# Transformer layer: causal grouped attention, layer norms, and a quantized gated MLP

A Trainium2 kernel in raw Bass, and a series of changes to it. Each change is traced through the code, then its result is given.

The attention part runs 16 turns, one per batch and key-value head, of 32 cells each; a cell is one 128-row query block of one head. In step c the Tensor engine computes scores into `sps[c % 2]`, the Vector engine masks them and takes the row extremum, and the Scalar engine applies `exp`. The reciprocal and normalisation follow two steps later, and the transposes with their high/low split three steps later. A `Plan` spreads the remaining products (queries, values, output projections) over the steps and assigns them PSUM banks. Each engine walks the same step list in its own job order, and counting semaphores order the four-slot rings `sc`, `nmax`, `rsum`, `rinv`, the two `tps` buffers and the four `pt` units.

## The inputs

The reference program's inputs, by name, type and shape:

~~~text
L0_attn_hidden_states: float32 [2, 1024, 512]
L0_attn_Wq: float32 [4096, 512]
L0_attn_Wkr: float32 [512, 512]
L0_attn_Wdk: float32 [512, 512]
L0_attn_Wupk: float32 [512, 512]
L0_attn_Wupv: float32 [1024, 512]
L0_attn_Wo: float32 [512, 4096]
L0_ffn_w1: int32 [5504, 64]
L0_ffn_s1: float32 [11008]
L0_ffn_w2: int32 [5504, 64]
L0_ffn_s2: float32 [11008]
L0_ffn_w3: int32 [5504, 64]
L0_ffn_s3: float32 [11008]
~~~

## The kernel

This version passes the check below. Parts that the changes do not touch are left out, as marked.

~~~python
from contextlib import ExitStack
import numpy as np
import concourse.bass as bass
from concourse import mybir
F32 = mybir.dt.float32
F32R = mybir.dt.float32r
BF16 = mybir.dt.bfloat16
I32 = mybir.dt.int32
ALU = mybir.AluOpType
ACT = mybir.ActivationFunctionType
B, S, D = 2, 1024, 512
HEADS, KV, HD = 32, 8, 128
GQ = HEADS // KV
GROUPS = B * KV
C = 512
F = 1376
P = 128
DC = D // P
TB = 512
NBLK = B * S // TB
QT = S // P
FT = (F + P - 1) // P
HI, LO = 0, 1
PASSES = ((HI, HI), (HI, LO), (LO, HI))
SCALE = float(1.0 / np.sqrt(np.float32(HD)))
MASKED = -1.0e30
EPS = 1e-5
CELLS = QT * GQ
LAG = 3
S_RING = 4
PT_UNITS = 4
UNITS = 12
def pieces(c):
    i = c // GQ
    first = c if i < 4 else 16 + 2 * (c - 16)
    out = [(first, 0, min(4, i + 1))]
    if i >= 4:
        out.append((first + 1, 4, i - 3))
    return out
PIECES = 48
def unit_of(i, j0):
    return i if i < 4 else 4 + 2 * (i - 4) + j0 // 4
UNIT_TILE = [0, 1, 2, 3, 4, 4, 5, 5, 6, 6, 7, 7]
FILL = [('pv', 6, -1, 0), ('wo', 5, -1, 1), ('q1', 0, 0, 2), ('pv', 7, -1, 3), ('wo', 6, -1, 5),
        ('wo', 7, -1, 9), ('q1', 1, 0, 0), ('pv', 0, 0, 9), ('q1', 2, 0, 0), ('pv', 1, 0, 8), ('q1', 3, 0, 3),
        ('wo', 0, 0, 14), ('wo', 1, 0, 14), ('pv', 2, 0, 16), ('pv', 3, 0, 20), ('wo', 2, 0, 20),
        ('q0', 0, 1, 20), ('wo', 3, 0, 20), ('q0', 1, 1, 20), ('pv', 4, 0, 22), ('q0', 2, 1, 22),
        ('wo', 4, 0, 21), ('pv', 5, 0, 25), ('q0', 3, 1, 27)]
ROOM = [29, 8, 9, 6, 5, 8, 12, 11, 10, 9, 7, 8, 8, 8, 9, 8, 9, 9, 11, 12, 8, 12, 12, 9, 13, 10, 12, 11, 13, 13,
        11, 7]
V_LATE = 3
FILL_FIRST = [('va', 3, 0, 0), ('va', 4, 0, 0), ('va', 5, 0, 2), ('q1', 0, 0, 4), ('va', 6, 0, 5),
              ('va', 7, 0, 6)] + FILL[6:]
ROOM_FIRST = [12, 8, 7, 7, 7, 7, 7, 7, 7, 4, 3] + ROOM[11:]
def part_of(step):
    return (step >= LAG) + (step >= 16) + (step >= 24)
ACT_ORDER = (("take", 0, "q", "normalise", 1, "exp", "weights"),
             ("take", "q", "normalise", 0, "exp", 1, "weights"),
             ("take", "normalise", 0, "exp", "weights", 1, "q"),
             ("take", "normalise", 0, "exp", "weights", 1, "q"))
DVE_ORDER = (("q", "max", "take", 0, 1),
             ("q", "max", "take", 0, 1),
             ("take", "q", "max", 0, 1),
             ("take", "max", "q", 0, 1))
PE_ORDER = (("scores", "fill", "fill", 0, "fill", 1),
            ("fill", "scores", 0, "fill", "fill", 1),
            ("scores", "fill", 0, "fill", 1, "fill"),
            ("scores", "fill", 0, "fill", 1, "fill"))
SHARES = ((1,), (0, 1), (1, 1.25, 1))
def products(kind, a):
    return 3 * (a + 1) if kind == "pv" else 12
class Plan:
    def __init__(self, fill, room):
        self.fill, self.room = fill, room
        self.bank = self.banks()
        self.spread = self.spread_out()
        self.done_at = {n: s for s in range(CELLS) for n, _a, b in self.spread[s] if b == products(*fill[n][:2])}
    def banks(self):
        here, turn = [], 0
        for kind, a, _g, _s in self.fill:
            here.append(2 + a if kind == "pv" and a < 2 else turn)
            turn ^= here[-1] < 2
        assert turn == 0
        return here
    def bank_done(self, done, n):
        return next((done[m] for m in range(n - 1, -1, -1) if self.bank[m] == self.bank[n]), None)
    def done_of(self, done, kind, a):
        return next((s for n, s in done.items() if self.fill[n][:2] == (kind, a)), None)
    def spread_out(self):
        fill = self.fill
        steps, n, at, done = [[] for _ in range(CELLS)], 0, 0, {}
        for s in range(CELLS):
            room = self.room[s] if s < CELLS - 1 else 10 ** 6
            while n < len(fill) and fill[n][3] <= s and room:
                kind, a, _g, _s = fill[n]
                if at == 0 and (self.bank_done(done, n) == s or kind == "wo" and self.done_of(done, "pv", a) == s):
                    break
                take = min(room, products(kind, a) - at)
                steps[s].append((n, at, at + take))
                room, at = room - take, at + take
                if at == products(kind, a):
                    done[n] = s
                    n, at = n + 1, 0
        assert n == len(fill)
        return steps
LOOP = Plan(FILL, ROOM)
FIRST = Plan(FILL_FIRST, ROOM_FIRST)
DONE_AT = LOOP.done_at
def plan_of(turn):
    return FIRST if turn == "first" else LOOP
def last_jobs(plan):
    return [(plan.bank[n], plan.fill[n][:3], s, plan.fill[n][3]) for n, s in plan.done_at.items() if s >= 12]
assert last_jobs(FIRST) == last_jobs(LOOP) and len(FILL) % 2 == len(FILL_FIRST) % 2 == 0
def cut(parts, weights):
    total, shares = sum(b - a for _n, a, b in parts), []
    ends = [round(total * sum(weights[:k]) / sum(weights)) for k in range(len(weights) + 1)]
    for lo, hi in zip(ends, ends[1:]):
        at, share = 0, []
        for place, a, b in parts:
            x, y = max(lo, at), min(hi, at + b - a)
            if x < y:
                share.append((place, a + x - at, a + y - at))
            at += b - a
        shares.append(share)
    return shares
def valid(n, turn):
    g = plan_of(turn).fill[n][2]
    return {"first": True, "loop": True, "last": g <= 0, "end": g < 0}[turn]
BEFORE = {"first": None, "loop": "loop", "last": "loop", "end": "last"}
def finished(step, turn, ago):
    s, shift = step - ago, 0
    if s < 0:
        turn = BEFORE[turn]
        if turn is None:
            return []
        s, shift = s + CELLS, -1
    if s >= CELLS:
        return []
    plan = plan_of(turn)
    return [(plan.bank[n], plan.fill[n][0], plan.fill[n][1], plan.fill[n][2] + shift)
            for n in sorted(plan.done_at) if plan.done_at[n] == s and valid(n, turn)]
def bank_before(n, turn):
    shift, bank = 0, plan_of(turn).bank[n]
    while True:
        n -= 1
        if n < 0:
            turn = BEFORE[turn]
            if turn is None:
                return None
            n, shift = len(plan_of(turn).fill) - 1, shift - 1
        if plan_of(turn).bank[n] == bank and valid(n, turn):
            return plan_of(turn).fill[n][0], plan_of(turn).fill[n][1], plan_of(turn).fill[n][2] + shift
def program(nc, x, xT, wqT, wkrT, wdkT, wupkT, wupvT, woT, w13p, s13p, w2p, s2p, cosT, sinT, shifts, out):
    xs_d = nc.dram_tensor("xs_d", [NBLK, P, 2, DC, TB], F32).ap()
    k_d = nc.dram_tensor("k_d", [GROUPS // 4, 4, P, 2, S], F32).ap()
    v_d = nc.dram_tensor("v_d", [GROUPS, P, QT, 2, HD], F32).ap()
    y_d = nc.dram_tensor("y_d", [B, QT, P, D], F32).ap()
    x1_d = nc.dram_tensor("x1_d", [NBLK, 4, P, D], F32).ap()
    layer(nc, x, xT, wqT, wkrT, wdkT, wupkT, wupvT, woT, w13p, s13p, w2p, s2p, cosT, sinT, shifts,
          xs_d, k_d, v_d, y_d, x1_d, out)
def words(ap):
    return ap.bitcast(F32)
def three_pass(nc, out, pairs, first=0, end=None):
    every = [(lhsT(a), rhs(b)) for lhsT, rhs in pairs for a, b in PASSES]
    for n in range(first, len(every) if end is None else end):
        ins = nc.tensor.matmul(out, *every[n], start=(n == 0), stop=(n == len(every) - 1))
    return ins
class LayerNorm:
# ... lines 169 to 176 left out
    def tile_statistics(self, g, tiles):
        for t in tiles:
            self.nc.vector.bn_stats(self.stats[:, t], self.tile(t)).then_inc(self.st, 1)
# ... lines 180 to 189 left out
    def statistics(self, dve, g):
        self.tile_statistics(g, range(4))
        self.variance(dve, g)
    def square_root(self, act, g):
        act.wait_ge(self.asked, g + 1)
        self.nc.scalar.activation(self.sd[:], self.var[:], ACT.Sqrt).then_inc(self.sqrt_done, 1)
    def reciprocal_root(self, dve, g):
        nc, var, sd, rs, tmp = self.nc, self.var[:], self.sd[:], self.rs[:], self.tmp[:]
        dve.wait_ge(self.asked, g + 1)
        dve.wait_ge(self.sqrt_done, g + 1)
        nc.vector.reciprocal(rs, sd).then_inc(self.link, 1)
        dve.wait_ge(self.link, 5 * g + 1)
        nc.vector.tensor_tensor(tmp, rs, rs, ALU.mult).then_inc(self.link, 1)
# ... lines 203 to 209 left out
    def scale_tiles(self, tiles):
        for t in tiles:
            self.nc.vector.tensor_scalar(self.tile(t), self.tile(t), self.mv[:, t, 0:1], self.rs[:, t:t + 1],
                                         ALU.subtract, ALU.mult).then_inc(self.done, 1)
    def normalise(self, dve, g):
        self.reciprocal_root(dve, g)
        self.scale_tiles(range(4))
def layer(nc, x, xT, wqT, wkrT, wdkT, wupkT, wupvT, woT, w13p, s13p, w2p, s2p, cosT, sinT, shifts,
          xs_d, k_d, v_d, y_d, x1_d, out):
    with ExitStack() as ctx:
        base = 32 * ((nc.sbuf_base + 31) // 32)
        K = 1024
        def at(offset, name, shape, dt):
            return nc.alloc_sbuf_tensor_at(name, shape, dt, offset=base + offset)
        def sem(name):
            return ctx.enter_context(nc.semaphore(name))
# ... lines 226 to 233 left out
        a_rt = at(124 * K, "a_rt", [P, 4, TB], F32)
        a_cosk = at(132 * K, "a_cos", [P, S], F32)
        a_sink = at(136 * K, "a_sin", [P, S], F32)
        a_wupv0 = at(140 * K, "a_wupv0", [P, 2, DC, 512], F32R)
        a_wupv1 = [at(156 * K, "a_wupv1_hi", [P, DC, 512], F32R), at(172 * K, "a_wupv1_lo", [P, DC, 512], F32R)]
        a_vs = at(164 * K, "a_vs", [P, 2, 4, 2, HD], F32R)
        a_cs = at(180 * K, "a_cs", [P, 2, DC, TB], F32R)
        a_later = at(76 * K, "a_later", [P, 2, DC, 512], F32)
        a_zero = at(180 * K, "a_zero", [P, 512], F32)
        kt = at(0, "b_kt", [P, 2, S], F32R)
        vt = at(8 * K, "b_vt", [P, QT, 2, HD], F32R)
        cosq = at(16 * K, "b_cos", [P, S], F32)
        sinq = at(20 * K, "b_sin", [P, S], F32)
        wq = at(24 * K, "b_wq", [P, GQ, 2, DC, HD], F32R)
        sc = at(40 * K, "b_sc", [P, S_RING, S], F32)
        sw = at(56 * K, "b_sw", [P, TB], F32)
        qf = at(58 * K, "b_qf", [P, TB], F32)
        qs = at(60 * K, "b_qs", [P, 2, GQ, 2, TB], F32R)
        xs = at(92 * K, "b_xs", [P, 2, DC, TB], F32R)
        pt = at(108 * K, "b_pt", [P, PT_UNITS, 2, 4, GQ * P], F32R)
        ot = at(172 * K, "b_ot", [P, 2, 2, GQ * P], F32R)
        wo = at(180 * K, "b_wo", [P, GQ, 2, D], F32R)
        wraw = at(196 * K, "b_wraw", [P, 2, 512], F32)
        ys = at(200 * K, "b_ys", [P, 2, D], F32)
        mask = at(204 * K, "b_mask", [P, S], BF16)
        ident = at(206 * K, "b_ident", [P, P], F32)
        spare = at(206 * K + 512, "b_spare", [P, 2], F32)
        a_nop = at(206 * K + 544, "a_nop", [P, 2], F32)
        nmax = at(206 * K + 576, "b_nmax", [P, S_RING], F32)
        rsum = at(206 * K + 608, "b_rsum", [P, S_RING], F32)
        rinv = at(206 * K + 640, "b_rinv", [P, S_RING], F32)
        sps = [ctx.enter_context(nc.psum_tensor(f"b_sps{i}", [P, S], F32)) for i in range(2)]
        tps = [ctx.enter_context(nc.psum_tensor(f"b_tps{i}", [P, 4, P], F32)) for i in range(2)]
        bank = [ctx.enter_context(nc.psum_tensor(f"b_ps{i}", [P, 512], F32)) for i in range(2)]
        a_bank = [sps[0][:, 0:TB], sps[0][:, TB:2 * TB], sps[1][:, 0:TB], sps[1][:, TB:2 * TB],
                  tps[0][:].rearrange("p j q -> p (j q)")]
        a_RING = len(a_bank)
        banks = [bank[0][:], bank[1][:], sps[0][:, TB:2 * TB], sps[1][:, TB:2 * TB]]
        a_first_in = [(sem(f"a_x0_in{k}"), sem(f"a_wdk_in{k}")) for k in range(DC)]
        a_first_hi, a_first_lo = sem("a_first_hi"), sem("a_first_lo")
        a_wkr_in = [sem(f"a_wkr_in{k}") for k in range(DC)]
        a_wkr_hi, a_wkr_lo = sem("a_wkr_hi"), [sem("a_wkr_lo0"), sem("a_wkr_lo1")]
        a_w_in = [sem(f"a_w_in{n}") for n in range(3)]
        a_zeroed = sem("a_zeroed")
        WARM = 12
# ... lines 279 to 305 left out
        LATE = [(wupkT, a_later[:, 0], lambda p: a_wupk[:, p]),
                (wupvT[:, :, 0:512], a_later[:, 1], lambda p: a_wupv0[:, p]),
                (wupvT[:, :, 512:1024], a_raw[:, 0], lambda p: a_wupv1[p][:])]
        CG, RG, NG, VG, GROUPS_A = 0, 4, 8, 12, 20
        END = NBLK - 1
        def a_count(t, g):
            return GROUPS_A * t + g + 1
        LAST = GROUPS - 1
        WPG = 8
        def thru(c):
            return pieces(c)[-1][0] + 1 if c >= 0 else pieces(c + CELLS)[-1][0] + 1 - PIECES
        def cell_at(step, it, turn):
            if step >= 0:
                return (it, step) if turn != "end" and step < CELLS else None
            return (it - 1, step + CELLS) if turn != "first" else None
        def scores_width(i):
            w = P * (i + 1)
            return [(0, max(w, 256))] if w <= 512 else [(0, w // 2), (w // 2, w)]
        def both_banks(ps, i):
            w = P * (i + 1)
            return ps[:, 0:w] if w <= 512 else ps[:, :].rearrange("p (b n) -> p b n", b=2)[:, :, 0:w // 2]
        def like_banks(ap, i):
            return ap if i < 4 else ap.rearrange("p (b n) -> p b n", b=2)
        def steps_of(turn):
            return range(CELLS) if turn != "end" else range(max(DONE_AT[n] for n in DONE_AT if FILL[n][2] < 0) + 3)
        def turns(engine, turn_of):
            turn_of(0, "first")
            with engine.Fori(1, LAST) as it:
                turn_of(it, "loop")
            turn_of(LAST, "last")
            turn_of(GROUPS, "end")
        WO_SPLIT = [DONE_AT[next(n for n, f in enumerate(FILL) if f[:2] == ("wo", 7))] + 1 + h for h in range(GQ)]
        WQ_SPLIT = [max(DONE_AT[n] for n, f in enumerate(FILL) if f[:2] == ("q1", 3)) + 1 + h for h in range(GQ)]
        WO_LOADS = [s - 4 for s in WO_SPLIT]
        WQ_LOADS = [max(WO_SPLIT[2 + h % 2] + 1, s - 4) if h < 2 else WQ_SPLIT[h - 2] + 1
# ... lines 341 to 348 left out
        UP_AT = (24, 32, 40, 48, 8, 108, 116, 124, 132, 156, 180)
        DOWN_AT = ((72, 74), (196, 198), (88, 90), (164, 166), (168, 170), (172, 174), (176, 178), (186, 188),
# ... lines 351 to 357 left out
        def c_xs(n):
            return c_xs_all[:, n % 2, 0:2 * DC * TB].rearrange("p (l k t) -> p l k t", l=2, k=DC)
# ... lines 360 to 371 left out
        LOADS = 5
        EARLY = 3
        C_TILES = 4
        WO7 = min(n for n in range(CELLS) if any(LOOP.fill[k][:2] == ("wo", 7) for k, _a, _b in LOOP.spread[n]))
        UPS = [("f", f) for f in range(FT)]
        TURN = [("t", (0, 1)), ("t", (2,)), ("t", (3,))]
        ITEMS = {"first": UPS[:10] + TURN[:1] + UPS[10:] + TURN[1:],
                 "next": UPS[:6] + [i for pair in zip(TURN, UPS[6:9]) for i in pair] + UPS[9:],
                 "last": UPS}
        NORM = {"first": (6, 7, 8), "next": (2, 2, 3), "last": (FT, FT, FT)}
        PER = len(ITEMS["next"])
        def before(n, index):
            return PER * n + index
        def bank_pair(place, tiles):
            return c_ab[ITEMS[place].index(("t", tiles)) % 2]
        def width(f):
            return min(P, F - f * P)
        def reuse(f):
            return 1 if f == 0 else 2
        def up_views(m, f, p):
            n = width(f)
            return c_up[f][:, p, m], c_sl[f % 2][:, m, 0:DC * n].rearrange("p (k c) -> p k c", k=DC)
# ... lines 394 to 396 left out
        def split_views(m, f, p):
            return up_views(m, f, p) if m < 2 else down_views(f, p)
# ... lines 399 to 415 left out
            def a_store_x(t):
                sp.dma_start(xs_d[t], words(a_xs[:, t % 2])).then_inc(a_xs_out, 16)
# ... lines 418 to 450 left out
            def load_v(it):
                sp.dma_start(words(vt[:]), v_d[it]).then_inc(v_in, 16)
            def load_xs(it, blk):
                sp.dma_start(words(xs[:]), xs_d[(it // KV) * 2 + blk]).then_inc(xs_in, 16)
# ... lines 455 to 460 left out
            def c_load_y(n):
                sp.dma_start(c_yb[:], blocks_of_y[n].rearrange("i p d -> p i d")).then_inc(c_y_in, 16)
# ... lines 463 to 465 left out
            def c_next_y(n):
                sp.wait_ge(c_x1_out, 16 * n)
                c_load_y(n)
            def c_load_x1(n):
                sp.dma_start(c_x1[:], x1_d[n].rearrange("i p d -> p i d")).then_inc(c_x1_in, 16)
# ... lines 471 to 494 left out
            def turn_of(it, turn):
                for step in steps_of(turn):
                    if turn == "last" and step == 17:
                        sp.wait_ge(add_done, 8 * GROUPS + ADD0)
                        c_load_y(0)
                        sp.wait_ge(s_done, CELLS * LAST + 16)
                        c_weights(0)
                    if turn == "end" and step == 0:
                        sp.wait_ge(s_done, CELLS * GROUPS)
                        c_weights(1)
                    if turn == "end" and step == 5:
                        c_weights(2)
                    if step == 0 and turn in ("loop", "last"):
                        sp.wait_ge(s_done, CELLS * it)
                        load_k(it)
                    for _bk, kind, a, g in finished(step, turn, 1):
                        if kind == "q0" and a == 3:
                            sp.wait_ge(q_mm, 8 * (it + g) + 4)
                            load_xs(it + g, 1)
                        if kind == "q1" and a == 3 and turn != "last":
                            sp.wait_ge(q_mm, 8 * (it + g) + 8)
                            load_xs(it + g + 1, 0)
                        if kind == "pv" and a == 7 and turn != "end":
                            sp.wait_ge(pv_done, QT * (it + g + 1) + PV0)
                            load_v(it + g + 1)
                    for _bk, kind, a, g in finished(step, turn, 2):
                        if kind == "va":
                            a_store_v(END, a)
                        if kind == "wo":
                            store_y(it + g, a)
                            if a + 2 < QT:
                                load_y(it + g, a + 2)
                            elif turn != "end":
                                load_y(it + g + 1, a + 2 - QT)
                    if turn != "end" and step in WO_LOADS:
                        load_wo(it, WO_LOADS.index(step))
                    if turn in ("first", "loop") and step in WQ_LOADS:
                        load_wq(it + 1, WQ_LOADS.index(step))
# ... lines 533 to 593 left out
        def _(pool):
# ... lines 595 to 599 left out
            nc.gpsimd.memset(mask[:], 0.0).then_inc(masked, 1)
            nc.gpsimd.memset(ident[:], 0.0).then_inc(masked, 1)
            pool.wait_ge(masked, 2)
            nc.gpsimd.affine_select(out=mask[:, S - P:S], in_=mask[:, S - P:S], compare_op=ALU.is_ge, fill=MASKED,
# ... lines 604 to 628 left out
            def turn_of(it, turn):
                for step in steps_of(turn):
                    for _bk, kind, h, g in finished(step, turn, 2):
                        if kind in ("q0", "q1"):
                            split_q(it + g, int(kind == "q1"), h)
                    for _bk, kind, h, g in finished(step, turn, 1):
                        if kind in ("q0", "q1"):
                            times_sin(it + g, int(kind == "q1"), h)
                    if turn != "end" and step in WO_SPLIT:
                        split_wo(it, WO_SPLIT.index(step))
                    if turn in ("first", "loop") and step in WQ_SPLIT:
                        split_wq(it + 1, WQ_SPLIT.index(step))
# ... lines 641 to 662 left out
        def _(act):
# ... lines 664 to 708 left out
            def a_v_hi(t, n, ps):
                act.wait_ge(a_mm, a_count(t, VG + n) + a_MM0)
                act.wait_ge(a_v_out[n % 2], 16 * (4 * t + n // 2) + a_OUT0)
                nc.scalar.activation(a_vs[:, n % 2, :, HI, :], ps.rearrange("p (g d) -> p g d", g=4),
                                     ACT.Copy).then_inc(a_part_hi, 1)
            def a_block_of(t, first):
                a_c_hi(t)
                if first:
# ... lines 717 to 771 left out
            def hi_ot(it, i, bk):
                act.wait_ge(pv_done, QT * it + i + 1 + PV0)
                act.wait_ge(wo_done, QT * it + i - 1 + WO0)
                nc.scalar.activation(ot[:, i % 2, HI], banks[bk], ACT.Copy).then_inc(ot_hi, 1)
            def take(bk, kind, it, a):
                if kind in ("q0", "q1"):
                    swap_q(it, int(kind == "q1"), a, bk)
# ... lines 779 to 830 left out
            def turn_of(it, turn):
                for step in steps_of(turn):
                    for job in ACT_ORDER[part_of(step)]:
                        if job == "take":
                            for bk, kind, a, g in finished(step, turn, 1):
                                take(bk, kind, it + g, a)
                        elif job == "normalise":
                            if cell := cell_at(step - 2, it, turn):
                                normalise(*cell)
                        elif job == "exp":
                            if cell := cell_at(step, it, turn):
                                exp(*cell)
                        elif job == "q":
                            for _bk, kind, a, g in finished(step, turn, 2):
                                if kind in ("q0", "q1"):
                                    hi_q(it + g, int(kind == "q1"), a)
                        elif job == "weights":
                            if turn != "end" and step in WO_SPLIT:
                                hi_wo(it, WO_SPLIT.index(step))
                            if turn in ("first", "loop") and step in WQ_SPLIT:
                                hi_wq(it + 1, WQ_SPLIT.index(step))
                        elif cell := cell_at(step - LAG, it, turn):
                            hi_pt(*cell, job)
                    if turn == "last" and step == CELLS - 1:
                        norm1.square_root(act, 0)
                        c_weights_hi(0, (0, 1))
                    if turn == "end" and step == 2:
                        c_weights_hi(0, (2,))
                    if turn == "end" and step == C_TILES - 1:
                        c_weights_hi(1, (0, 1))
                    if turn == "end" and step == C_TILES:
                        for t in range(4):
                            c_tile_hi(t)
                    if turn == "end" and step == WO7 - 1:
                        c_weights_hi(1, (2,))
                    if turn == "end" and step == WO7:
                        c_weights_hi(2)
# ... lines 868 to 892 left out
        def _(dve):
# ... lines 894 to 956 left out
            def scores_there(it, c):
                dve.wait_ge(s_done, CELLS * it + c + 1)
                dve.wait_ge(t_done, PIECES * it + thru(c - S_RING) + TD0)
            def mask_max(it, c):
                i, slot = c // GQ, c % S_RING
                w = P * (i + 1)
                nc.vector.tensor_tensor_reduce(out=like_banks(sc[:, slot, 0:w], i), in0=both_banks(sps[c % 2], i),
                                               in1=like_banks(mask[:, S - w:S], i),
                                               scale=-SCALE, scalar=3.0e38, op0=ALU.add, op1=ALU.min,
                                               accum_out=nmax[:, slot:slot + 1]).then_inc(sc_done, 1)
            def reciprocal(it, c):
                slot = c % S_RING
                dve.wait_ge(exp_done, CELLS * it + c + 1)
                nc.vector.reciprocal(rinv[:, slot:slot + 1], rsum[:, slot:slot + 1]).then_inc(rinv_done, 1)
            def lo_pt(it, c, which):
                i, h = c // GQ, c % GQ
# ... lines 973 to 984 left out
            def add_y(it, i, bk):
                dve.wait_ge(wo_done, QT * it + i + 1 + WO0)
                dve.wait_ge(y_in[i % 2], 16 * (4 * it + i // 2 + 1))
                nc.vector.tensor_tensor(ys[:, i % 2], banks[bk], ys[:, i % 2], ALU.add).then_inc(y_added, 1)
            def take(bk, kind, it, a):
                if kind in ("q0", "q1"):
                    cos_q(it, int(kind == "q1"), a, bk)
# ... lines 992 to 1000 left out
            def c_unpack(f, parts):
                n, b = width(f), f % 2
                down = c_pk[b][0:n, 2].rearrange("p (c m) -> p c m", c=4)
                for part in parts:
                    if part == 0:
                        dve.wait_ge(c_pk_in[b], 16 * LOADS * (f // 2 + 1))
                        for m in range(2):
                            v = c_pk[b][:, m, 0:DC * n]
                            nc.vector.tensor_scalar(v, v, c_sh[:, 0, 0:1], c_sh[:, 0, 1:2], ALU.logical_shift_left,
                                                    ALU.arith_shift_right).then_inc(c_shifted, 1)
                    elif part in (1, 2):
                        dve.wait_ge(c_shifted, 4 * f + part)
                        c_multiply(f, part - 1, P, DC * n)
                    elif part == 3:
                        nc.vector.tensor_tensor(down, down, c_sh[0:n, 1:5, 0:1].broadcast_to((n, 4, P)),
                                                ALU.logical_shift_left).then_inc(c_shifted, 1)
                    elif part == 4:
                        dve.wait_ge(c_shifted, 4 * f + 3)
                        nc.vector.tensor_tensor(down, down, c_sh[0:n, 1:5, 1:2].broadcast_to((n, 4, P)),
                                                ALU.arith_shift_right).then_inc(c_shifted, 1)
                    else:
                        dve.wait_ge(c_shifted, 4 * f + 4)
                        c_multiply(f, 2, n, D)
# ... lines 1024 to 1028 left out
            def c_transposed_lo(n, place, tiles):
                for j, t in enumerate(tiles):
                    dve.wait_ge(c_t_hi, 4 * n + t + 1)
                    nc.vector.tensor_tensor(c_xs(n)[:, LO, :, t * P:(t + 1) * P],
                                            bank_pair(place, tiles)[j].rearrange("p (k t) -> p k t", k=DC),
                                            c_xs(n)[:, HI, :, t * P:(t + 1) * P], ALU.subtract)\
                        .then_inc(c_ab_free if t == tiles[-1] else c_t_lo, 1)
            def c_gate(n, index, f):
                k, w = FT * n + f, width(f)
# ... lines 1038 to 1046 left out
            def c_residual(n, tiles=range(4)):
                for t in tiles:
                    if t == 0:
                        dve.wait_ge(c_x1_in, 16 * n + 16)
                    if t < 3:
                        dve.wait_ge(c_y_done, 3 * n + t + 1)
                    else:
                        dve.wait_ge(c_h_used, FT * (n + 1) + HU0)
                    nc.vector.tensor_tensor(norm2.tile(t), c_y[t], norm2.tile(t), ALU.add).then_inc(c_z_done, 1)
# ... lines 1056 to 1067 left out
            def c_block_of(n, place):
                for index, (kind, what) in enumerate(ITEMS[place]):
                    if kind == "t":
                        c_transposed_lo(n + 1, place, what)
                        continue
                    ahead = what + EARLY if place == "first" and what + EARLY < FT else None
                    c_gate(n, index, what)
                    if what == 0 and place != "first":
                        c_residual(n - 1)
                    if ahead:
                        c_unpack(ahead, (0,))
                    c_hidden_lo(n, what)
                    if ahead:
                        c_unpack(ahead, (1, 2, 3, 4, 5))
                    if what == 0 and place != "first":
                        c_statistics2(n - 1)
                    if what == 1 and place != "first":
                        norm2.normalise(dve, n - 1)
                    if what == NORM[place][0]:
                        dve.wait_ge(c_y_in, 16 * n + 32)
                        norm1.tile_statistics(n + 1, (0, 1))
                    if what == NORM[place][1]:
                        norm1.tile_statistics(n + 1, (2, 3))
                        norm1.variance(dve, n + 1)
                    if what == NORM[place][2]:
                        norm1.normalise(dve, n + 1)
            def turn_of(it, turn):
                for step in steps_of(turn):
                    here = cell_at(step, it, turn)
                    for job in DVE_ORDER[part_of(step)]:
                        if job == "take":
                            for bk, kind, a, g in finished(step, turn, 1):
                                take(bk, kind, it + g, a)
                        elif job == "max":
                            if here:
                                scores_there(*here)
                            if cell := cell_at(step - 2, it, turn):
                                reciprocal(*cell)
                            elif here:
                                nc.vector.memset(spare[:, step:step + 1], 0.0)
                            if here:
                                mask_max(*here)
                        elif job == "q":
                            for _bk, kind, a, g in finished(step, turn, 2):
                                if kind in ("q0", "q1"):
                                    add_q(it + g, int(kind == "q1"), a)
                        elif cell := cell_at(step - LAG, it, turn):
                            lo_pt(*cell, job)
                    if turn == "last" and 20 <= step < 24:
                        if step == 20:
                            dve.wait_ge(c_y_in, 16)
                        norm1.tile_statistics(0, (step - 20,))
                    if turn == "last" and step == 24:
                        norm1.variance(dve, 0)
                    if turn == "last" and 26 <= step:
                        if step == 26:
                            dve.wait_ge(c_sh_in, 16)
                        c_unpack(0, (step - 26,))
                    if turn == "end" and step == 0:
                        norm1.reciprocal_root(dve, 0)
                    if turn == "end" and step < 2:
                        norm1.scale_tiles((2 * step, 2 * step + 1))
                    if turn == "end" and step == C_TILES - 1:
                        c_unpack(1, (0, 1, 2))
                    if turn == "end" and step == C_TILES:
                        for t in range(4):
                            c_tile_lo(t)
                    if turn == "end" and step == WO7 - 1:
                        c_unpack(1, (3, 4, 5))
                    if turn == "end" and step == WO7:
                        c_unpack(2, range(6))
# ... lines 1139 to 1165 left out
            turns(dve, turn_of)
            c_block_of(0, "first")
            with dve.Fori(1, END) as n:
                c_block_of(n, "next")
            c_block_of(END, "last")
            c_last_sum()
            norm2.normalise(dve, END)
        @block.tensor
        def _(pe):
            pe.sem_inc(a_mm, a_MM0)
# ... lines 1176 to 1182 left out
            def a_project(w, m, src):
                return [(lambda p, k=k: w(p)[:, k, m * P:(m + 1) * P], lambda p, k=k: src[:, p, k]) for k in range(DC)]
# ... lines 1185 to 1188 left out
            def a_first_latents():
                pe.wait_ge(a_zeroed, 1)
                for n in range(WARM):
                    nc.tensor.matmul(a_bank[4], a_zero[:, 0:P].bitcast(F32R), a_zero[:].bitcast(F32R),
                                     start=True, stop=True)
                pairs = [a_project(lambda p: a_wdk[:, p], m, a_xs[:, 0]) for m in range(4)]
# ... lines 1195 to 1209 left out
            def a_values(n):
                w, tt = LATE[1 + n % 2][2], n // 2
                return [(lambda p, k=k: a_cs[:, p, k, tt * P:(tt + 1) * P], lambda p, k=k: w(p)[:, k])
                        for k in range(DC)]
            def scores(it, c):
                i, h = c // GQ, c % GQ
                if c == 0 and type(it) is int and it == 0:
                    pe.wait_ge(a_bank_free, a_count(END, VG + V_LATE - 1) + a_FREE0)
                if c == 0:
                    pe.wait_ge(k_in, 64 * (it + 1))
                pe.wait_ge(q_lo, 8 * it + 4 * (i // 4) + h + 1 + QLO0)
                pe.wait_ge(sc_done, CELLS * it + c + 1)
                if c in (16, 17):
                    pe.wait_ge(ot_lo, QT * it + c - 16 + 1)
                q = (i % 4) * P
                for k, (a, b) in enumerate(scores_width(i)):
                    last = three_pass(nc, sps[c % 2][:, 512 * k:512 * k + b - a],
                                      [(lambda p: qs[:, i // 4, h, p, q:q + P], lambda p: kt[:, p, a:b])])
                last.then_inc(s_done, 1)
            def transposes(it, c, piece):
                n, j0, nj = piece
                pe.wait_ge(norm_done, CELLS * it + c + 1)
                pe.wait_ge(pt_lo, PIECES * it + n + 1)
                for j in range(nj):
                    last = nc.tensor.transpose(tps[n % 2][:, j], sc[:, c % S_RING, (j0 + j) * P:(j0 + j + 1) * P],
                                               ident[:])
                last.then_inc(t_done, 1)
            def c_transposes(n, place, tiles):
                pe.wait_ge(norm1.done, 4 * n + tiles[-1] + 1)
                for j, t in enumerate(tiles):
                    for k in range(DC):
                        last = nc.tensor.transpose(bank_pair(place, tiles)[j][:, k * P:(k + 1) * P],
                                                   c_yb[:, t, k * P:(k + 1) * P], ident[:])
                    last.then_inc(c_t_done, 1)
            def c_first_tiles():
                pe.wait_ge(sc_done, CELLS * GROUPS + SC0)
                for t in range(4):
                    pe.wait_ge(norm1.done, t + 1)
                    for k in range(DC):
                        last = nc.tensor.transpose(c_ab[t // 2][t % 2][:, k * P:(k + 1) * P],
                                                   c_yb[:, t, k * P:(k + 1) * P], ident[:])
                    last.then_inc(c_t_done, 1)
            def c_hidden_products(n, index, f):
# ... lines 1253 to 1258 left out
            def c_item(n, index, kind, what, place="next"):
                if type(n) is not int or before(n, index) > 1:
                    pe.wait_ge(c_ab_free, before(n, index) - 1)
                if kind == "t":
                    c_transposes(n + 1, place, what)
                else:
                    c_hidden_products(n, index, what)
            def c_down(n, f):
# ... lines 1267 to 1271 left out
                for t in range(4):
                    for k, (a, b) in enumerate(PASSES):
                        last = nc.tensor.matmul(c_y[t], c_hs[0:w, f % 2, a, t * P:(t + 1) * P], c_w2[f][b][0:w],
                                                start=(f == 0 and k == 0), stop=(f == FT - 1 and k == 2))
                    if f == FT - 1 and t < 3:
                        last.then_inc(c_y_done, 1)
                last.then_inc(c_h_used, 1)
            def c_block_of(n, place):
                todo = list(enumerate(ITEMS[place]))[1:]
                for f in range(FT):
                    while todo:
                        index, (kind, what) = todo.pop(0)
                        c_item(n, index, kind, what, place)
                        if kind == "f" and (f < FT - 2 or not todo):
                            break
                        if todo and todo[0][1] == TURN[2] and f < FT - 1:
                            break
                    if place == "first":
                        c_down(n, f)
                    if f == FT - 1 and place == "first":
                        pe.wait_ge(c_ab_free, PER)
                    if f == FT - 1 and place != "last":
                        c_item(n + 1, 0, "f", 0)
                    if place != "first":
                        c_down(n, f)
            def bank_taken(kind, a, it):
                if kind == "pv":
                    pe.wait_ge(ot_lo, QT * it + a + 1)
                elif kind == "wo":
                    pe.wait_ge(y_added, QT * it + a + 1)
                elif kind == "va":
                    pe.wait_ge(a_bank_free, a_count(END, VG + a) + a_FREE0)
                else:
                    pe.wait_ge(q_cos, 8 * it + 4 * int(kind == "q1") + a + 1)
            def head_products(h, bk, a, b):
                return three_pass(nc, banks[bk], [(lambda p, k=k: wq[:, h, p, k], lambda p, k=k: xs[:, p, k])
                                                    for k in range(DC)], a, b)
            def queries(it, blk, h, bk, a, b):
# ... lines 1310 to 1312 left out
                ins = head_products(h, bk, a, b)
                if b == products("q0", h):
                    ins.then_inc(q_mm, 1)
            def values(it, i, bk, a, b):
# ... lines 1317 to 1338 left out
            def fill(it, turn, parts):
                for n, a, b in parts:
                    if not valid(n, turn):
                        continue
                    kind, t, g, _s = plan_of(turn).fill[n]
                    bk = plan_of(turn).bank[n]
                    if a == 0 and bk < 2 and (before := bank_before(n, turn)):
                        bank_taken(before[0], before[1], it + before[2])
                    elif a == 0 and bk < 2:
                        pe.wait_ge(q_cos, GQ - 1 + n)
                    if kind == "pv":
                        values(it + g, t, bk, a, b)
                    elif kind == "wo":
                        project(it + g, t, bk, a, b)
                    elif kind == "va":
                        late_values(t, bk, a, b)
                    else:
                        queries(it + g, int(kind == "q1"), t, bk, a, b)
            def turn_of(it, turn):
                for step in range(CELLS):
                    if turn == "end" and step == C_TILES:
                        c_first_tiles()
                    if turn == "end" and step == WO7:
                        pe.wait_ge(c_x0_lo, 4)
                        c_item(0, 0, "f", 0)
                    parts = plan_of(turn).spread[step]
                    here, cell = cell_at(step, it, turn), cell_at(step - LAG, it, turn)
                    if step == 0:
                        fill(it, turn, parts)
                        parts = []
                    ts = pieces(cell[1]) if cell else []
                    shares = cut(parts, SHARES[len(ts)])
                    for job in PE_ORDER[part_of(step)]:
                        if job == "scores":
                            if here:
                                scores(*here)
                        elif job == "fill":
                            if shares:
                                fill(it, turn, shares.pop(0))
                        elif job < len(ts):
                            transposes(*cell, ts[job])
            def a_all_values(t):
                for n in range(8):
                    if n == 0:
                        pe.wait_ge(a_w_lo, 1)
                    if n == 1:
                        pe.wait_ge(a_wd_lo, 2)
                    a_group(t, VG + n, a_values(n))
# ... lines 1387 to 1396 left out
            for h in range(GQ):
                if h >= 2:
                    pe.wait_ge(q_cos, h - 1)
                queries(0, 0, h, h % 2, 0, products("q0", h))
                if h < V_LATE:
                    a_group(END, VG + h, a_values(h))
# ... lines 1403 to 1405 left out
            pe.wait_ge(y_added, QT * GROUPS)
            c_block_of(0, "first")
            with pe.Fori(1, END) as n:
                c_block_of(n, "next")
            c_block_of(END, "last")
def kernel(L0_attn_hidden_states, L0_attn_Wq, L0_attn_Wkr, L0_attn_Wdk, L0_attn_Wupk, L0_attn_Wupv, L0_attn_Wo,
# ... lines 1412 to 1415 left out
    def chunked(wT, n):
        return wT.reshape(DC, P, n).transpose(1, 0, 2)
    def quads(w):
        w = np.asarray(w).reshape(2, 4, 2, 32, D).transpose(0, 2, 1, 3, 4).reshape(512, D)
        return chunked(w.T, 512)
    def packed_up(w):
        w = np.asarray(w).reshape(F, 4, 64).transpose(2, 1, 0)
        return np.concatenate([w, w])
    def scales_up(s):
        return np.asarray(s).reshape(F, 4, 2).transpose(2, 1, 0)
    def by_tile(w1, w3):
        both = np.stack([w1, w3], axis=1)
        return np.concatenate([both[..., f * P:(f + 1) * P].reshape(len(both), -1) for f in range(FT)], axis=1)
# ... lines 1429 to 1440 left out
    for k in range(5):
        low = (p if k == 0 else (F % P * (k - 1) + p) % P) >= 64
        shifts[:, k, 0] = np.where(low, 28, 0)
        shifts[:, k, 1] = np.where(low, 28, 4)
# ... lines 1445 to 1460 left out
    for name, a in arrays.items():
        a = np.ascontiguousarray(a)
        feeds[f"in_{name}"] = a
        args.append(nc.dram_tensor(f"in_{name}", a.shape, mybir.dt.from_np(a.dtype), kind="ExternalInput").ap())
    args.append(nc.dram_tensor("out", (NBLK, 4, P, D), F32, kind="ExternalOutput").ap())
# ... lines 1466 to 1469 left out
~~~

## The check

Each version is built for the chip and then run in the instruction-level simulator with its race detector on. The run must end, and the outputs must be finite and agree with the reference within bounds. A version can fail by a data race (a PSUM bank conflict among them), a semaphore race, a deadlock, NaN or inf, wrong values, a read of memory that it has not written, or a refusal by the build. The simulator fills memory that was never written with NaN and refuses most reads of bytes that still belong to an earlier tile.

## Change 1, to the kernel above

~~~diff
--- before.py
+++ after.py
@@ -58,7 +58,7 @@
              ("take", "q", "normalise", 0, "exp", 1, "weights"),
              ("take", "normalise", 0, "exp", "weights", 1, "q"),
              ("take", "normalise", 0, "exp", "weights", 1, "q"))
-DVE_ORDER = (("q", "max", "take", 0, 1),
+DVE_ORDER = (("take", "q", "max", 0, 1),
              ("q", "max", "take", 0, 1),
              ("take", "q", "max", 0, 1),
              ("take", "max", "q", 0, 1))
@@ -1094,6 +1094,8 @@
             def turn_of(it, turn):
                 for step in steps_of(turn):
                     here = cell_at(step, it, turn)
+                    if cell := cell_at(step - 2, it, turn):
+                        reciprocal(*cell)
                     for job in DVE_ORDER[part_of(step)]:
                         if job == "take":
                             for bk, kind, a, g in finished(step, turn, 1):
@@ -1101,11 +1103,8 @@
                         elif job == "max":
                             if here:
                                 scores_there(*here)
-                            if cell := cell_at(step - 2, it, turn):
-                                reciprocal(*cell)
-                            elif here:
-                                nc.vector.memset(spare[:, step:step + 1], 0.0)
-                            if here:
+                                if type(it) is not int:
+                                    nc.vector.memset(spare[:, step % 2:step % 2 + 1], 0.0)
                                 mask_max(*here)
                         elif job == "q":
                             for _bk, kind, a, g in finished(step, turn, 2):
@@ -1368,7 +1367,7 @@
                         parts = []
                     ts = pieces(cell[1]) if cell else []
                     shares = cut(parts, SHARES[len(ts)])
-                    for job in PE_ORDER[part_of(step)]:
+                    for job in (0, 1, "scores") if step == 0 else PE_ORDER[part_of(step)]:
                         if job == "scores":
                             if here:
                                 scores(*here)
~~~

The change calls `reciprocal` at the head of every Vector step, reorders the early Vector jobs, moves the `spare` memset from the first two steps of the first turn to every step of the loop turn, and puts step 0's transposes before `scores`. Two things are to be checked: whether `rinv` and `nmax` slots are free when `reciprocal` and `mask_max` write them, and whether step 0's transposes wait only on counts reachable before `scores(it, 0)`.

`reciprocal(it, c)` now runs once per cell, at the head of Vector step c + 2, and writes `rinv[:, c % 4]`. The slot's earlier user is cell c - 4. Two steps before, on the same queue, `scores_there(it, c)` waited for `t_done` through `thru(c - S_RING)`; those transposes had waited for `norm_done` of cell c - 4, so its `normalise` has read the slot. `mask_max(it, c)` sits behind that wait too, and behind `exp_done` of cell c - 2, so the `exp` of c - 4 is over and the `nmax` slot is free. The head wait needs only Scalar step c - 2. A `spare` column is rewritten two steps later, behind the `s_done` of scores that reuse `sps[c % 2]` and so waited for the earlier `mask_max`.

At step 0 `cell_at(-3)` is cell 29 of turn it - 1, pieces 42 and 43. `normalise` of cell 29 belongs to Scalar step 31 of that turn. The two `tps` buffers last held pieces 40 and 41 of cell 28, which `lo_pt` handles in Vector step 31. Nothing here needs `scores(it, 0)`. The early `fill` has emptied `parts`, so the shorter job tuple drops no product, and the first turn has no piece.

Verdict: it passes the check.

Result: the version passed the check.

## Change 2, on top of change 1

~~~diff
--- before.py
+++ after.py
@@ -52,6 +52,8 @@
 FILL_FIRST = [('va', 3, 0, 0), ('va', 4, 0, 0), ('va', 5, 0, 2), ('q1', 0, 0, 4), ('va', 6, 0, 5),
               ('va', 7, 0, 6)] + FILL[6:]
 ROOM_FIRST = [12, 8, 7, 7, 7, 7, 7, 7, 7, 4, 3] + ROOM[11:]
+FILL_LAST = [f for f in FILL if f[0] != "q0"]
+ROOM_LAST = ROOM[:16] + [5, 5, 5, 6, 6, 6, 6, 6, 8, 8, 8, 8, 9, 9, 10, 10]
 def part_of(step):
     return (step >= LAG) + (step >= 16) + (step >= 24)
 ACT_ORDER = (("take", 0, "q", "normalise", 1, "exp", "weights"),
@@ -105,9 +107,10 @@
         return steps
 LOOP = Plan(FILL, ROOM)
 FIRST = Plan(FILL_FIRST, ROOM_FIRST)
+LAST_TURN = Plan(FILL_LAST, ROOM_LAST)
 DONE_AT = LOOP.done_at
 def plan_of(turn):
-    return FIRST if turn == "first" else LOOP
+    return {"first": FIRST, "last": LAST_TURN}.get(turn, LOOP)
 def last_jobs(plan):
     return [(plan.bank[n], plan.fill[n][:3], s, plan.fill[n][3]) for n, s in plan.done_at.items() if s >= 12]
 assert last_jobs(FIRST) == last_jobs(LOOP) and len(FILL) % 2 == len(FILL_FIRST) % 2 == 0
~~~

The change gives the last turn its own plan, `LAST_TURN`, whose job list omits the "q0" jobs and whose later steps have different room. Two things are to be checked: whether the banks that `FILL_LAST` assigns are handed over correctly to the "end" turn through `bank_before` and `finished`, and whether "pv" jobs free the `pt` units before `hi_pt` and `lo_pt` need them, without a circular wait.

The "end" turn still uses `LOOP`, but `bank_before` and `finished` step back through `plan_of("last")`. There `wo` 4 holds bank 0 and `pv` 5 bank 1. `pv` 6 thus waits for `y_added` of tile 4 and `wo` 5 for `ot_lo` of tile 5. The banks are handed over.

From step 16 the list holds 12 + 12 + 9 + 12 + 12 + 12 = 69 products before `pv` 4, and `ROOM_LAST` gives steps 16 to 26 exactly 69. `pv` 4 does 8 of its 15 products in step 27 and the other 7 in step 28, cut 2, 3, 2 around the transposes. Cell 24 (tile 6) fills unit 8, which shares `pt` slot 0 with unit 4, tile 4. So `hi_pt` of piece 32, at Scalar step 27, needs `pv` 4 complete.

In step 28, after two of the seven products, the Tensor queue meets piece 34 of cell 25. It waits for `pt_lo` >= 48 * 15 + 35, because `tps[0]` still holds piece 32. `lo_pt` of piece 32 needs `hi_pt` of piece 32, which needs the five products queued behind piece 34. The circle is closed.

Verdict: it deadlocks.

Result: the version deadlocked.

~~~text
DeadlockException: Deadlock detected!
simulate(): machine quiescent with 38 timeline(s) still parked — deadlock:
  core 0 I-1223: parked on SemWait { wait: SyncWait { sync_type: semaphore, id: 187, ant_name: Some("c_w_hi"), wait_mode: sem_ge_imm, wait_value: Some(1), wait_reg: None }, receive_overhead_ns: 35 }
  core 0 I-1225: parked on DeviceAcquire { device: Engine { engine: Pool, component: WAIT_STAGE }, role: OTHER, parts: DeviceParts { mask: 65535, mode: 0 } }
  core 0 I-1227: parked on DeviceAcquire { device: Engine { engine: Pool, component: WAIT_STAGE }, role: OTHER, parts: DeviceParts { mask: 65535, mode: 0 } }
  core 0 I-1229: parked on DeviceAcquire { device: Engine { engine: Pool, component: WAIT_STAGE }, role: OTHER, parts: DeviceParts { mask: 65535, mode: 0 } }
[cut]
~~~

## Change 3, on top of change 1

~~~diff
--- before.py
+++ after.py
@@ -52,6 +52,8 @@
 FILL_FIRST = [('va', 3, 0, 0), ('va', 4, 0, 0), ('va', 5, 0, 2), ('q1', 0, 0, 4), ('va', 6, 0, 5),
               ('va', 7, 0, 6)] + FILL[6:]
 ROOM_FIRST = [12, 8, 7, 7, 7, 7, 7, 7, 7, 4, 3] + ROOM[11:]
+FILL_LAST = FILL[:16] + [FILL[19], FILL[17], FILL[22], FILL[21]]
+ROOM_LAST = ROOM[:16] + [6, 6, 6, 6, 7, 7, 7, 6, 7, 7, 7, 7, 7, 8, 8, 12]
 def part_of(step):
     return (step >= LAG) + (step >= 16) + (step >= 24)
 ACT_ORDER = (("take", 0, "q", "normalise", 1, "exp", "weights"),
@@ -105,9 +107,10 @@
         return steps
 LOOP = Plan(FILL, ROOM)
 FIRST = Plan(FILL_FIRST, ROOM_FIRST)
+LAST_TURN = Plan(FILL_LAST, ROOM_LAST)
 DONE_AT = LOOP.done_at
 def plan_of(turn):
-    return FIRST if turn == "first" else LOOP
+    return {"first": FIRST, "last": LAST_TURN}.get(turn, LOOP)
 def last_jobs(plan):
     return [(plan.bank[n], plan.fill[n][:3], s, plan.fill[n][3]) for n, s in plan.done_at.items() if s >= 12]
 assert last_jobs(FIRST) == last_jobs(LOOP) and len(FILL) % 2 == len(FILL_FIRST) % 2 == 0
@@ -1367,7 +1370,7 @@
                         parts = []
                     ts = pieces(cell[1]) if cell else []
                     shares = cut(parts, SHARES[len(ts)])
-                    for job in (0, 1, "scores") if step == 0 else PE_ORDER[part_of(step)]:
+                    for job in PE_ORDER[part_of(step)]:
                         if job == "scores":
                             if here:
                                 scores(*here)
~~~

The change gives the last turn a plan without "q0" jobs, with "pv" 4 ahead of "wo" 3 and "pv" 5 ahead of "wo" 4, and returns step 0 to `PE_ORDER`. Two things are to be checked: whether the `ot` slots and banks are released in the order that the new list needs, and whether `scores` ahead of step 0's transposes waits on nothing those transposes must supply.

The new list ends `pv` 4, `wo` 3, `pv` 5, `wo` 4 on banks 0, 1, 0, 1, and `ROOM_LAST` completes them at steps 26, 28, 30 and 31. `hi_ot` waits for `wo_done` of tile i - 2: tile 4 needs `wo` 2, done at 24, and tile 5 needs `wo` 3, queued ahead of `pv` 5. Bank 0 passes to `pv` 5 through `ot_lo` of tile 4, a Vector job of step 27; bank 1 passes to `wo` 4 through `y_added` of tile 3, a job of step 29. In the "end" turn `bank_before` returns `pv` 5 for `pv` 6 and `wo` 4 for `wo` 5. Unit 8 takes unit 4's `pt` slot at Scalar step 27, after `pv` 4; unit 10 takes unit 6's at step 31, after `pv` 5.

Step 0's transposes are pieces 42 and 43 of cell 29. `scores(it, 0)` waits for `k_in`, whose load needs all 32 scores of the turn before; for `q_lo` of a query job done at step 23; and for `sc_done`. Even `mask_max` of cell 31 needs `t_done` only through cell 27. No wait involves the transposes of cell 29.

Verdict: it passes the check.

Result: the version passed the check.

## Change 4, to the kernel above

~~~diff
--- before.py
+++ after.py
@@ -246,6 +246,7 @@
         sinq = at(20 * K, "b_sin", [P, S], F32)
         wq = at(24 * K, "b_wq", [P, GQ, 2, DC, HD], F32R)
         sc = at(40 * K, "b_sc", [P, S_RING, S], F32)
+        sct = at(40 * K, "b_sct", [P, S_RING, S], F32R)
         sw = at(56 * K, "b_sw", [P, TB], F32)
         qf = at(58 * K, "b_qf", [P, TB], F32)
         qs = at(60 * K, "b_qs", [P, 2, GQ, 2, TB], F32R)
@@ -257,6 +258,7 @@
         ys = at(200 * K, "b_ys", [P, 2, D], F32)
         mask = at(204 * K, "b_mask", [P, S], BF16)
         ident = at(206 * K, "b_ident", [P, P], F32)
+        identr = at(206 * K, "b_identr", [P, P], F32R)
         spare = at(206 * K + 512, "b_spare", [P, 2], F32)
         a_nop = at(206 * K + 544, "a_nop", [P, 2], F32)
         nmax = at(206 * K + 576, "b_nmax", [P, S_RING], F32)
@@ -1231,8 +1233,8 @@
                 pe.wait_ge(norm_done, CELLS * it + c + 1)
                 pe.wait_ge(pt_lo, PIECES * it + n + 1)
                 for j in range(nj):
-                    last = nc.tensor.transpose(tps[n % 2][:, j], sc[:, c % S_RING, (j0 + j) * P:(j0 + j + 1) * P],
-                                               ident[:])
+                    last = nc.tensor.transpose(tps[n % 2][:, j].bitcast(F32R), sct[:, c % S_RING, (j0 + j) * P:(j0 + j + 1) * P],
+                                               identr[:])
                 last.then_inc(t_done, 1)
             def c_transposes(n, place, tiles):
                 pe.wait_ge(norm1.done, 4 * n + tiles[-1] + 1)
~~~

The change declares F32R tensors `sct` and `identr` at the addresses of `sc` and `ident`, and makes the attention transposes read them and write `tps` as F32R. Two things are to be checked: whether the build and the simulator accept F32R operands whose bytes were written through `sc` and `ident`, and whether the transposes leave in `tps` every bit that the `hi_pt` and `lo_pt` split needs.

`ident` is filled by the Pool engine through its own name, starting with `nc.gpsimd.memset(ident[:], 0.0)`, and `sc` by `mask_max`, whose `out` is `like_banks(sc[:, slot, 0:w], i)`. `sct` and `identr` are separate tensors made by `at(...)` at 40 K and 206 K; they are not views. The kernel's usual change of type, `words(ap)`, is a `bitcast` of the same tensor. No line writes through `sct` or `identr`. Their only reader is `transposes`, first for cell 0 at Tensor step 3. There `identr[:]` names bytes that have belonged to `ident` since the Pool's setup, and the check refuses such a read. The refused identity operand is enough to end the run.

As for the values, the Trainium skill's PSUM page says a transpose writes its input dtype uncast, and `tps[n % 2][:, j].bitcast(F32R)` keeps 4-byte elements. By that rule the split functions would not lack a bit, but they are never reached. On a chip both names are the same bytes, read behind the same waits as before; only the simulator's ownership rule is broken.

Verdict: it reads memory that it has not written, or goes out of bounds.

Result: the version read memory that it had not written, or went out of bounds.

~~~text
RuntimeError: Attempt to read data for sbuf tensor b_identr_85 (id: 42) accessed memory that's potentially conflicting with
  - b_ident_84 (line 223, 
~~~

## Change 5, to the kernel above

~~~diff
--- before.py
+++ after.py
@@ -52,6 +52,8 @@
 FILL_FIRST = [('va', 3, 0, 0), ('va', 4, 0, 0), ('va', 5, 0, 2), ('q1', 0, 0, 4), ('va', 6, 0, 5),
               ('va', 7, 0, 6)] + FILL[6:]
 ROOM_FIRST = [12, 8, 7, 7, 7, 7, 7, 7, 7, 4, 3] + ROOM[11:]
+FILL_LAST = FILL[:16] + [FILL[19], FILL[17], FILL[22], FILL[21]]
+ROOM_LAST = ROOM[:16] + [6, 6, 6, 6, 7, 7, 7, 6, 7, 7, 7, 7, 7, 8, 8, 12]
 def part_of(step):
     return (step >= LAG) + (step >= 16) + (step >= 24)
 ACT_ORDER = (("take", 0, "q", "normalise", 1, "exp", "weights"),
@@ -246,6 +248,7 @@
         sinq = at(20 * K, "b_sin", [P, S], F32)
         wq = at(24 * K, "b_wq", [P, GQ, 2, DC, HD], F32R)
         sc = at(40 * K, "b_sc", [P, S_RING, S], F32)
+        sct = at(40 * K, "b_sct", [P, S_RING, S], F32R)
         sw = at(56 * K, "b_sw", [P, TB], F32)
         qf = at(58 * K, "b_qf", [P, TB], F32)
         qs = at(60 * K, "b_qs", [P, 2, GQ, 2, TB], F32R)
@@ -257,6 +260,7 @@
         ys = at(200 * K, "b_ys", [P, 2, D], F32)
         mask = at(204 * K, "b_mask", [P, S], BF16)
         ident = at(206 * K, "b_ident", [P, P], F32)
+        identr = at(206 * K, "b_identr", [P, P], F32R)
         spare = at(206 * K + 512, "b_spare", [P, 2], F32)
         a_nop = at(206 * K + 544, "a_nop", [P, 2], F32)
         nmax = at(206 * K + 576, "b_nmax", [P, S_RING], F32)
@@ -1231,8 +1235,8 @@
                 pe.wait_ge(norm_done, CELLS * it + c + 1)
                 pe.wait_ge(pt_lo, PIECES * it + n + 1)
                 for j in range(nj):
-                    last = nc.tensor.transpose(tps[n % 2][:, j], sc[:, c % S_RING, (j0 + j) * P:(j0 + j + 1) * P],
-                                               ident[:])
+                    last = nc.tensor.transpose(tps[n % 2][:, j].bitcast(F32R), sct[:, c % S_RING, (j0 + j) * P:(j0 + j + 1) * P],
+                                               identr[:])
                 last.then_inc(t_done, 1)
             def c_transposes(n, place, tiles):
                 pe.wait_ge(norm1.done, 4 * n + tiles[-1] + 1)
~~~

The change adds the lists `FILL_LAST` and `ROOM_LAST`, and makes the attention transposes read `sct` and `identr`, F32R tensors at the addresses of `sc` and `ident`, into `tps` as F32R. Two things are to be checked: whether values in `tps` stay accurate enough for `hi_pt` and `lo_pt`, and whether F32R reads of bytes written through `sc` and `ident` are accepted and correctly ordered.

`FILL_LAST` and `ROOM_LAST` are read by no line: `plan_of` still returns `FIRST` or `LOOP`. What runs differently is `transposes`. Its output `tps[n % 2][:, j].bitcast(F32R)` is a 4-byte view of the same PSUM tensor, and the Trainium skill's PSUM page says a transpose writes its input dtype uncast. Nothing here takes bits from what `hi_pt` and `lo_pt` split.

The inputs are another matter. `sct` and `identr` are allocated with `at(...)` as tensors of their own over 40 K and 206 K. The bytes are written under other names: `mask_max` writes `sc[:, slot, 0:w]`, and the Pool engine fills `ident`, beginning with `nc.gpsimd.memset(ident[:], 0.0)`. The order is the one of the kernel above: the wait for `norm_done` >= 32 * it + c + 1 still stands before every transpose of cell c.

Ownership fails, though. At Tensor step 3 of the first turn, cell 0's transpose reads `identr[:]` while those bytes still belong to `ident`, and the check refuses the read. One refused operand ends the run. On a chip the addresses coincide, so only the simulator's rule is broken.

Verdict: it reads memory that it has not written, or goes out of bounds.

Result: the version read memory that it had not written, or went out of bounds.

~~~text
RuntimeError: Attempt to read data for sbuf tensor b_identr_85 (id: 42) accessed memory that's potentially conflicting with
  - b_ident_84 (line 225, 
~~~
